# Attention loop regrouped from single-step slots into two-step units on the PE, ACT, DVE and Pool engines

A Trainium2 kernel in raw Bass, reviewed for correctness before it was run.

## The reference

~~~python
import numpy as np
import jax
import jax.numpy as jnp
def _softmax(x, axis=-1):
    return jax.nn.softmax(x, axis=axis)
def _gelu(x):
    return jax.nn.gelu(x, approximate=True)
def _silu(x):
    return jax.nn.silu(x)
def _sigmoid(x):
    return jax.nn.sigmoid(x)
def _layernorm(x, axis=-1, eps=1e-05):
    m = jnp.mean(x, axis=axis, keepdims=True)
    v = jnp.var(x, axis=axis, keepdims=True)
    return (x - m) / jnp.sqrt(v + eps)
def _scatter_add(tgt, idx, src, axis=0):
    return tgt.at[idx].add(src)
def _segment_sum(src, seg, n):
    return jax.ops.segment_sum(src, seg, n)
kernel_name = 'mk_prb_d1_jaxref_r8_7d2ec1'
def setup_inputs(seed: int=0):
    np.random.seed(seed)
    _w = jnp.asarray
    def _L0_attn_setup():
        import jax, jax.numpy as jnp
        import numpy as np
        B, T, C = (2, 256, 256)
        N_HEAD, N_KV, HEAD_DIM = (32, 8, 64)
        REPEATS = N_HEAD // N_KV
        WINDOW = 128
        ROPE_BASE = 10000.0
        def _rope(q, k):
            D = q.shape[-1]
            inv_freq = 1.0 / ROPE_BASE ** (jnp.arange(0, D, 2, dtype=jnp.float32) / D)
            ang = jnp.arange(q.shape[2], dtype=jnp.float32)[:, None] * inv_freq[None, :]
            cos = jnp.concatenate([jnp.cos(ang), jnp.cos(ang)], axis=-1)
            sin = jnp.concatenate([jnp.sin(ang), jnp.sin(ang)], axis=-1)
            def rot_half(x):
                x1, x2 = jnp.split(x, 2, axis=-1)
                return jnp.concatenate([-x2, x1], axis=-1)
            def apply(x):
                return x * cos + rot_half(x) * sin
            return (apply(q), apply(k))
        key = jax.random.key(seed)
        ks = jax.random.split(key, 5)
        s = 0.02
        return {'x': jax.random.normal(ks[0], (B, T, C), jnp.float32), 'Wq': jax.random.normal(ks[1], (C, N_HEAD * HEAD_DIM), jnp.float32) * s, 'Wk': jax.random.normal(ks[2], (C, N_KV * HEAD_DIM), jnp.float32) * s, 'Wv': jax.random.normal(ks[3], (C, N_KV * HEAD_DIM), jnp.float32) * s, 'Wo': jax.random.normal(ks[4], (N_HEAD * HEAD_DIM, C), jnp.float32) * s}
    _L0_attn_in = _L0_attn_setup()
    def _L0_ffn_setup():
        import jax, jax.numpy as jnp
        import numpy as np
        HIDDEN = 256
        INTER = 1024
        SCALE = 64.0
        def fwht(x):
            orig_shape = x.shape
            n = orig_shape[-1]
            x = x.reshape(-1, n)
            h = 1
            while h < n:
                x = x.reshape(-1, n // (2 * h), 2, h)
                a, b = (x[:, :, 0, :], x[:, :, 1, :])
                x = jnp.stack([a + b, a - b], axis=2).reshape(-1, n)
                h *= 2
            return (x / jnp.sqrt(jnp.asarray(n, x.dtype))).reshape(orig_shape)
        key = jax.random.key(seed)
        ks = jax.random.split(key, 8)
        inp = jax.random.normal(ks[0], (4, 256, HIDDEN), dtype=jnp.float32)
        SU_ug = jnp.where(jax.random.bernoulli(ks[1], 0.5, (HIDDEN,)), 1.0, -1.0).astype(jnp.float32)
        SU_dp = jnp.where(jax.random.bernoulli(ks[2], 0.5, (INTER,)), 1.0, -1.0).astype(jnp.float32)
        Wscale_ug = jax.random.uniform(ks[3], (2 * INTER,), jnp.float32, 0.5, 1.5)
        Wscale_dp = jax.random.uniform(ks[4], (HIDDEN,), jnp.float32, 0.5, 1.5)
        W_up = jax.random.normal(ks[5], (INTER, HIDDEN), dtype=jnp.float32) * 0.02
        W_gate = jax.random.normal(ks[6], (INTER, HIDDEN), dtype=jnp.float32) * 0.02
        W_down = jax.random.normal(ks[7], (HIDDEN, INTER), dtype=jnp.float32) * 0.02
        return {'input': inp, 'SU_ug': SU_ug, 'SU_dp': SU_dp, 'Wscale_ug': Wscale_ug, 'Wscale_dp': Wscale_dp, 'W_up': W_up, 'W_gate': W_gate, 'W_down': W_down}
    _L0_ffn_in = _L0_ffn_setup()
    _d = {'L0_attn_x': _L0_attn_in['x'], 'L0_attn_Wq': _L0_attn_in['Wq'], 'L0_attn_Wk': _L0_attn_in['Wk'], 'L0_attn_Wv': _L0_attn_in['Wv'], 'L0_attn_Wo': _L0_attn_in['Wo'], 'L0_ffn_SU_ug': _L0_ffn_in['SU_ug'], 'L0_ffn_SU_dp': _L0_ffn_in['SU_dp'], 'L0_ffn_Wscale_ug': _L0_ffn_in['Wscale_ug'], 'L0_ffn_Wscale_dp': _L0_ffn_in['Wscale_dp'], 'L0_ffn_W_up': _L0_ffn_in['W_up'], 'L0_ffn_W_gate': _L0_ffn_in['W_gate'], 'L0_ffn_W_down': _L0_ffn_in['W_down']}
    _x0 = _d['L0_attn_x']
    _d['L0_attn_x'] = jax.random.normal(jax.random.fold_in(jax.random.key(seed), 1), (8, 512, 256), dtype=_x0.dtype)
    del _x0
    return _d
def reference(L0_attn_x, L0_attn_Wq, L0_attn_Wk, L0_attn_Wv, L0_attn_Wo, L0_ffn_SU_ug, L0_ffn_SU_dp, L0_ffn_Wscale_ug, L0_ffn_Wscale_dp, L0_ffn_W_up, L0_ffn_W_gate, L0_ffn_W_down):
    def _L0_attn_ref(x, Wq, Wk, Wv, Wo):
        import jax, jax.numpy as jnp
        import numpy as np
        B, T, C = (2, 256, 256)
        N_HEAD, N_KV, HEAD_DIM = (32, 8, 64)
        REPEATS = N_HEAD // N_KV
        WINDOW = 128
        ROPE_BASE = 10000.0
        def _rope(q, k):
            D = q.shape[-1]
            inv_freq = 1.0 / ROPE_BASE ** (jnp.arange(0, D, 2, dtype=jnp.float32) / D)
            ang = jnp.arange(q.shape[2], dtype=jnp.float32)[:, None] * inv_freq[None, :]
            cos = jnp.concatenate([jnp.cos(ang), jnp.cos(ang)], axis=-1)
            sin = jnp.concatenate([jnp.sin(ang), jnp.sin(ang)], axis=-1)
            def rot_half(x):
                x1, x2 = jnp.split(x, 2, axis=-1)
                return jnp.concatenate([-x2, x1], axis=-1)
            def apply(x):
                return x * cos + rot_half(x) * sin
            return (apply(q), apply(k))
        Bx, Tx, Cx = x.shape
        q = (x @ Wq).reshape(Bx, Tx, N_HEAD, HEAD_DIM).transpose(0, 2, 1, 3)
        k = (x @ Wk).reshape(Bx, Tx, N_KV, HEAD_DIM).transpose(0, 2, 1, 3)
        v = (x @ Wv).reshape(Bx, Tx, N_KV, HEAD_DIM).transpose(0, 2, 1, 3)
        q, k = _rope(q, k)
        qg = q.reshape(Bx, N_KV, REPEATS, Tx, HEAD_DIM)
        scale = 1.0 / jnp.sqrt(jnp.float32(HEAD_DIM))
        scores = jnp.einsum('bgrtd,bgsd->bgrts', qg, k) * scale
        i = jnp.arange(Tx)[:, None]
        j = jnp.arange(Tx)[None, :]
        allowed = (j <= i) & (i - j < WINDOW)
        scores = jnp.where(allowed, scores, -jnp.inf)
        attn = jax.nn.softmax(scores.astype(jnp.float32), axis=-1).astype(q.dtype)
        out = jnp.einsum('bgrts,bgsd->bgrtd', attn, v)
        out = out.reshape(Bx, N_HEAD, Tx, HEAD_DIM).transpose(0, 2, 1, 3).reshape(Bx, Tx, N_HEAD * HEAD_DIM)
        return out @ Wo
    def _L0_ffn_ref(input, SU_ug, SU_dp, Wscale_ug, Wscale_dp, W_up, W_gate, W_down):
        import jax, jax.numpy as jnp
        import numpy as np
        HIDDEN = 256
        INTER = 1024
        SCALE = 64.0
        def fwht(x):
            orig_shape = x.shape
            n = orig_shape[-1]
            x = x.reshape(-1, n)
            h = 1
            while h < n:
                x = x.reshape(-1, n // (2 * h), 2, h)
                a, b = (x[:, :, 0, :], x[:, :, 1, :])
                x = jnp.stack([a + b, a - b], axis=2).reshape(-1, n)
                h *= 2
            return (x / jnp.sqrt(jnp.asarray(n, x.dtype))).reshape(orig_shape)
        n = SU_ug.shape[0]
        x = input.reshape(-1, n)
        x = fwht(x * SU_ug) / SCALE
        x_up = x @ W_up.T * (Wscale_ug[:INTER] * SCALE)
        x_gate = x @ W_gate.T * (Wscale_ug[INTER:] * SCALE)
        x = jax.nn.silu(x_gate) * x_up
        x = fwht(x * SU_dp) / SCALE
        x = x @ W_down.T * (Wscale_dp * SCALE)
        return x.reshape(input.shape)
    x = L0_attn_x
    xn = _layernorm(x, axis=-1)
    x = x + _L0_attn_ref(xn, L0_attn_Wq, L0_attn_Wk, L0_attn_Wv, L0_attn_Wo) + _L0_ffn_ref(xn, L0_ffn_SU_ug, L0_ffn_SU_dp, L0_ffn_Wscale_ug, L0_ffn_Wscale_dp, L0_ffn_W_up, L0_ffn_W_gate, L0_ffn_W_down)
    return x
_drawn_inputs = setup_inputs
def setup_inputs(seed=0):
    import zlib
    import numpy as np
    out = dict(_drawn_inputs(seed))
    spreads = {}
    factors = {'L0_attn_Wq': 8.0, 'L0_attn_Wk': 8.0, 'L0_ffn_Wscale_ug': 3.958, 'L0_ffn_Wscale_dp': 5.499}
    for name, (base, spread) in spreads.items():
        noise = np.random.default_rng([zlib.crc32(name.encode()), seed]).standard_normal(out[name].shape)
        drawn = base * np.exp(spread * noise) if base else spread * noise
        out[name] = jnp.asarray(drawn.astype(out[name].dtype))
    for name, factor in factors.items():
        out[name] = (out[name] * factor).astype(out[name].dtype)
    return out
~~~

## The kernel before

This version passed the check below.

Parts that the change does not touch are left out, as marked.

~~~python
import concourse.bass as bass
from concourse import mybir
from contextlib import ExitStack
def attention_and_ffn_block(
    nc: bass.Bass,
    x: bass.AP,
    wq: bass.AP,
    wk: bass.AP,
    wv: bass.AP,
    wo: bass.AP,
    su_in: bass.AP,
    su_mid: bass.AP,
    scale_gate_up: bass.AP,
    scale_down: bass.AP,
    w_gate_up: bass.AP,
    w_down: bass.AP,
    cos: bass.AP,
    sin: bass.AP,
    hadamard: bass.AP,
    identity: bass.AP,
    out: bass.AP,
):
# ... lines 23 to 25 left out
    ALU = mybir.AluOpType
    ACT = mybir.ActivationFunctionType
    AX = mybir.AxisListType
    P = 128
    BATCH, T, C = x.shape
    NH, NKV, D = 32, 8, 64
    HALF = D // 2
    REP = NH // NKV
    CT = C // P
    TT = T // P
    F = w_down.shape[0]
    FT = F // P
    STEPS = NKV * TT
    EPS = 1e-5
    MASKED = -3.0e38
    KV_PER_TILE = P // HALF
    SIDES = NKV // KV_PER_TILE
    ROPE_JOBS = [("k", 0), ("q", 0), ("q", 1), ("q", 2), ("q", 3), ("q", 4), ("k", 1), ("q", 5), ("q", 6), ("q", 7)]
    JOBS = len(ROPE_JOBS)
    K_STACKED = 4 * 16
    Q_STACKED = REP * 2 * 16
    def job(kind, n):
        return ROPE_JOBS.index((kind, n))
    NEXT = 1
    LAST_SLOT = STEPS + 2
    ROPE_SLOTS = {("q", 2, 0): (0, 1), ("q", 3, 0): (4, 5), ("q", 4, 0): (6, 8), ("k", 1, 0): (10, 12),
                  ("q", 5, 0): (14, 16), ("q", 6, 0): (18, 20), ("q", 7, 0): (22, 24), ("k", 0, NEXT): (28, 30),
                  ("q", 0, NEXT): (32, 34)}
    NORM_SLOT = 25
    WQ_SPLIT_IN_FFN = {1: 2, 3: 3}
    WQ_SPLIT_SLOT = {4: 4, 9: 5, 12: 6, 20: 7}
    WO_SPLIT_SLOT = {2: 0, 3: 1, **{4 * g + 4: g for g in range(2, NKV)}}
    def rope_jobs(b, n, stage):
        return [(kind, m, b + ahead) for (kind, m, ahead), slots in ROPE_SLOTS.items()
                if slots[stage] == n and b + ahead < BATCH]
    def fillers(b, n):
        found = []
        if 2 <= n < TT:
            found.append(("v", b, 0, n))
        for part in range(2):
            found += [(kind, row, m, part) for kind, m, row in rope_jobs(b, n, part)]
        if n >= TT + 3 and n % TT == 3:
            found.append(("wo", b, n // TT - 1, 0))
        if n >= 2 * TT + 1 and n % TT == 1:
            found.append(("wo", b, n // TT - 2, 1))
        if n == NORM_SLOT + 1 and b + 1 < BATCH:
            found += [("x", b + 1, 0, c) for c in range(CT)]
        return found
    HIDDEN_AFTER = {0: [0, 1], 1: [2, 3], 2: [4, 5], 3: [6, 7]}
    USES = [("x", 0, 0, 0), ("x", 0, 0, 1), ("k", 0, 0, 0), ("k", 0, 0, 1), ("q", 0, 0, 0), ("q", 0, 0, 1)]
    for b in range(BATCH):
        for n in range(4):
            for j in HIDDEN_AFTER[n]:
                if n == 1 and j == HIDDEN_AFTER[n][0]:
                    USES += [("q", b, n, 0), ("gate", b, j, 0), ("q", b, n, 1), ("up", b, j, 0)]
                else:
                    USES += [("gate", b, j, 0), ("up", b, j, 0)]
                if b and not n:
                    USES.append(("wo", b - 1, NKV - 1, j))
        USES += [("v", b, 0, 0), ("v", b, 0, 1)]
        for n in range(LAST_SLOT + 1):
            USES += fillers(b, n)
    USES += [("wo", BATCH - 1, NKV - 1, part) for part in range(2)]
    TURN = {what: u for u, what in enumerate(USES)}
    assert len(TURN) == len(USES)
    def place(*what):
        return TURN[what] % 2, TURN[what] + 1
    def masks_upto(n):
        return n - n // TT
    MASKS = masks_upto(STEPS - 1)
    def stacked(b, g, semaphores, each):
        return semaphores[g % 2], (b * (NKV // 2) + g // 2 + 1) * each
    ctx = ExitStack()
    with ctx:
        def sb(name, shape, dt=fp32):
            return ctx.enter_context(nc.sbuf_tensor(name, shape, dt))
        def sem(name):
            return ctx.enter_context(nc.semaphore(name))
        with ExitStack() as prologue:
            wq_stage = prologue.enter_context(nc.sbuf_tensor("wq_stage", [P, 2, 2, CT, 2 * P], fp32))
            wo_stage = prologue.enter_context(nc.sbuf_tensor("wo_stage", [P, 2, 2, REP // 2, C], fp32))
            kv_stage = prologue.enter_context(nc.sbuf_tensor("kv_stage", [P, 2, CT, NKV * D], fp32))
# ... lines 108 to 115 left out
        wq_split_d = nc.dram_tensor("wq_split_d", [NKV, P, 2, CT, 2 * P], fp32).ap()
        wo_split_d = nc.dram_tensor("wo_split_d", [NKV, P, 2, REP // 2, C], fp32).ap()
# ... lines 118 to 135 left out
        with ExitStack() as prologue:
            gu_stage = prologue.enter_context(nc.sbuf_tensor("gu_stage", [P, CT, 2 * F], fp32))
# ... lines 138 to 162 left out
        S = ctx.enter_context(nc.psum_tensor("S", [P, 2, 2, 2, 2 * P], fp32))
        TR = ctx.enter_context(nc.psum_tensor("TR", [P, REP, P], fp32))
        O = ctx.enter_context(nc.psum_tensor("O", [P, 512], fp32))
        O_half = [O[:, 0:2 * P].rearrange("p (s m q) -> p s m q", s=2, m=2),
                  TR[:, 0:2, :].rearrange("p s (m q) -> p s m q", m=2)]
        PROJ = ctx.enter_context(nc.psum_tensor("PROJ", [P, 2, 512], fp32))
# ... lines 169 to 246 left out
        CONSTS = 5
        @block.sync
        def _(sp):
# ... lines 250 to 299 left out
            for b in range(BATCH):
# ... lines 301 to 322 left out
                stack_q(1)
                if b + 1 < BATCH:
                    wait_apart(sp, "sp", acc_init, b + 1)
                    sp.dma_start(x_in[:, :, :], x[b + 1, :, :].rearrange("(t p) c -> p t c", p=P)
                                 ).then_inc(x_loaded, 16)
                stack_k(1)
                if not b:
                    save_wq(2)
                load_wq(b, 4)
                for n in range(2, NKV):
                    order = (stack_q, stack_k) if n == KV_PER_TILE else (stack_k, stack_q)
                    for stack in order:
                        stack(n)
                    if not b and n == 2:
                        save_wo(0)
                        save_wo(1)
                    if n >= 3:
                        if not b and n >= 5:
                            save_wo(n - 3)
                        load_wo(b, n - 1)
                    m = {2: 5, 3: 6, 5: 7}.get(n)
                    if m:
                        if not b:
                            save_wq(m - 2)
                        load_wq(b, m)
                    if n >= 6:
                        if not b:
                            save_wq(n)
                        if b + 1 < BATCH:
                            load_wq(b + 1, n - 6)
                if not b:
                    save_wo(5)
                load_wo(b, 7)
                if b + 1 < BATCH:
                    if not b:
                        save_wo(6)
                    load_wo(b + 1, 0)
                    if not b:
                        save_wo(7)
                    load_wo(b + 1, 1)
                wait_apart(sp, "sp", wo_added, (b + 1) * 2 * NKV + 2 * NKV)
                sp.dma_start(out[b, :, :].rearrange("(t p) c -> p t c", p=P),
                             acc[:, :, :]).then_inc(out_stored, 16)
            sp.wait_ge(out_stored, 16 * (BATCH + 1))
        @block.gpsimd
        def _(pool):
# ... lines 369 to 372 left out
            nc.gpsimd.affine_select(out=later_key[:, :, :], in_=later_key[:, :, :], compare_op=ALU.is_gt,
                                    fill=0.0, base=0, pattern=[[0, REP], [1, P]],
                                    channel_multiplier=-1).then_inc(const_done, 1)
            pool.wait_ge(const_done, 3)
            nc.gpsimd.tensor_copy(diagonal_key[:, :, :], later_key[:, :, :]).then_inc(const_done, 1)
            pool.wait_ge(const_done, 4)
            nc.gpsimd.memset(diagonal_key[0:P // 2, :, P // 2:P], 0).then_inc(const_done, 1)
            def rotate(row, kind, n):
                if kind == "q" and n >= 2:
                    pool.wait_ge(*stacked(row, n - 2, q_stacked, Q_STACKED))
                elif kind == "q" and row:
                    pool.wait_ge(*stacked(row - 1, NKV + n - 2, q_stacked, Q_STACKED))
                if kind == "k" and (n or row):
# ... lines 386 to 392 left out
                nc.gpsimd.tensor_tensor(y[:, 1, :], prod[:, 2, :], prod[:, 1, :], ALU.add
                                        ).then_inc(rotated, 1)
            rotate(0, "k", 0)
            pool.wait_ge(wd_in, 16)
            for level in range(3):
# ... lines 398 to 407 left out
            for b in range(BATCH):
                def normalise(n):
                    wait_apart(pool, "pool", rinv_done, b * STEPS + n + 1)
                    e = e_sb[:, n % 2, :, :]
                    r = rinv[:, n % 2, :].rearrange("p (r o) -> p r o", o=1).to_broadcast([P, REP, P])
                    nc.gpsimd.tensor_tensor(e, e, r, ALU.mult).then_inc(norm_done, 1)
                def mask(n):
                    wait_apart(pool, "pool", t_copied, b * STEPS + n + 1)
                    if n >= 4:
                        pool.wait_ge(pv_done, b * STEPS + n - 3)
                    nc.gpsimd.affine_select(out=p_cur[:, n % 4, :, :], in_=pt_sb[:, n % 4, :, :], compare_op=ALU.is_ge,
                                            fill=0.0, base=0, pattern=[[0, REP], [1, P]],
                                            channel_multiplier=-1).then_inc(p_masked, 1)
                def value_step(i):
                    pool.wait_ge(v_done, b * TT + i + 1)
                    nc.gpsimd.tensor_tensor(v_step[:, i - 1, :], v_sb[:, i, :], v_sb[:, i - 1, :], ALU.subtract
                                            ).then_inc(v_stepped, 1)
                if not b:
                    rotate(b, "q", 0)
                pool.wait_ge(x_loaded, b * 16 + 16)
                wait_apart(pool, "pool", out_stored, b * 16 + 16)
                nc.gpsimd.tensor_copy(acc[:, :, :], x_in[:, :, :]).then_inc(acc_init, 1)
                rotate(b, "q", 1)
                for n in range(LAST_SLOT + 1):
                    if 1 <= n <= STEPS:
                        normalise(n - 1)
                    if 2 <= n <= STEPS + 1 and (n - 2) % TT:
                        mask(n - 2)
                    if n in (0, 3, 4):
                        value_step(max(n - 1, 1))
                    for kind, m, row in rope_jobs(b, n, 1):
                        rotate(row, kind, m)
        @block.scalar
        def _(act):
            act.dma_start(ident[:, :], identity).then_inc(ident_in, 16)
            act.dma_start(had[:, :, :], hadamard.rearrange("s p n -> p s n")).then_inc(consts_in, 16)
            act.dma_start(su_in_sb[:, :], su_in).then_inc(consts_in, 16)
            act.dma_start(su_mid_sb[:, :], su_mid).then_inc(consts_in, 16)
            act.dma_start(rope_sb[:, 0, :], cos).then_inc(consts_in, 16)
            act.dma_start(rope_sb[:, 1, :], sin).then_inc(consts_in, 16)
            def deviation(row):
                act.wait_ge(var_done, row + 1)
                nc.scalar.activation(std[:, :], var_eps[:, :], ACT.Sqrt).then_inc(std_done, 1)
            def load_table(function):
                nc.scalar.activation(spare[:, :], ident[:, 0:1], function)
            def x_high(row, c):
                bank, filled = place("x", row, 0, c)
                act.wait_ge(proj_ready, filled)
                nc.scalar.activation(xt_p[0][:, c, :], PROJ[:, bank, :], ACT.Copy).then_inc(xt_hi_done, 1)
            def wq_high(m):
                act.wait_ge(wq_raw[m % 2], 16 * (m // 2 + 1))
                nc.scalar.activation(wq_ring[:, m % 2, 0, :, :], wq_stage[:, m % 2, 1, :, :], ACT.Copy, scale=D ** -0.5
                                     ).then_inc(wq_hi_done, 1)
            def wo_high(g):
                act.wait_ge(wo_raw[g % 2], 16 * (g // 2 + 1))
                nc.scalar.activation(wo_ring[:, g % 2, 0, :, :], wo_stage[:, g % 2, 1, :, :], ACT.Copy
# ... lines 464 to 466 left out
            nc.scalar.activation(wk_p[0][:, :, :], kv_stage[:, 0, :, :], ACT.Copy).then_inc(w_hi, 1)
            x_high(0, 0)
            x_high(0, 1)
            wq_high(0)
            for n in range(CT * 4):
                k, c = divmod(n, CT)
                act.wait_ge(fold_scaled, n + 1)
                nc.scalar.activation(wgu_p[0][:, c, k * 512:(k + 1) * 512], folded[:, n % 2, :], ACT.Copy
                                     ).then_inc(fold_hi, 1)
            wq_high(1)
            act.wait_ge(wv_in, 16)
            nc.scalar.activation(wv_p[0][:, :, :], kv_stage[:, 1, :, :], ACT.Copy).then_inc(w_hi, 1)
# ... lines 479 to 482 left out
            for b in range(BATCH):
# ... lines 484 to 487 left out
                def silu(j):
# ... lines 489 to 492 left out
                    nc.scalar.activation(silu_sb, PROJ[:, bank, :], ACT.Silu).then_inc(silu_done, 1)
                def exps(n):
                    act.wait_ge(max_done, b * STEPS + n + 1)
                    for r in range(REP):
# ... lines 497 to 499 left out
                    last.then_inc(exp_done, 1)
                def t_copy(n):
                    act.wait_ge(t_ready, b * STEPS + n + 1)
                    if n >= 4:
                        act.wait_ge(pv_done, b * STEPS + n - 3)
                    nc.scalar.activation(pt_sb[:, n % 4, :, :], TR[:, :, :], ACT.Copy).then_inc(t_copied, 1)
                def o_copy(pair):
                    i = 2 * pair % TT
                    act.wait_ge(pv_done, b * STEPS + 2 * pair + 2)
                    for a in range(2):
                        last = nc.scalar.activation(o_half(0, i, a), O_half[a].rearrange("p s m q -> p m s q"), ACT.Copy)
# ... lines 511 to 518 left out
                h_high(0)
                if not b:
                    for n in range(FT // 2):
                        wd_high(n)
                for n in range(1, 4):
                    hidden = HIDDEN_AFTER[n]
                    for j in hidden:
                        silu(j)
                        h_high(j - 1)
                    if not b and n in WQ_SPLIT_IN_FFN:
                        wq_high(WQ_SPLIT_IN_FFN[n])
                h_high(FT - 1)
                if b + 1 < BATCH:
                    deviation(b + 1)
                load_table(ACT.Exp)
                v_copy(0)
                v_copy(1)
                for n in range(LAST_SLOT + 1):
                    for kind, row, m, part in fillers(b, n):
                        if kind == "v":
                            v_copy(part)
                        elif kind == "x" and part == 0:
                            x_high(row, part)
                    if 2 <= n <= STEPS + 1:
                        t_copy(n - 2)
                    if n < STEPS:
                        exps(n)
                    if n == STEPS - 1 and b + 1 < BATCH:
                        load_table(ACT.Silu)
                    for kind, row, m, part in fillers(b, n):
                        if kind == "x" and part == 1:
                            x_high(row, part)
                    if n >= 4 and n % 2 == 0:
                        o_copy((n - 4) // 2)
                    if not b and n in WQ_SPLIT_SLOT:
                        wq_high(WQ_SPLIT_SLOT[n])
                    if not b and n in WO_SPLIT_SLOT:
                        wo_high(WO_SPLIT_SLOT[n])
        @block.vector
        def _(dve):
            def low(dst, full, high):
                return nc.vector.tensor_tensor(dst, full, high.bitcast(fp32), ALU.subtract)
            def low_scaled(dst, full, high):
                return nc.vector.scalar_tensor_tensor(out=dst, in0=full, scalar=D ** -0.5, in1=high.bitcast(fp32),
                                                      op0=ALU.mult, op1=ALU.subtract)
            dve.sem_inc(wo_added, 2 * NKV)
            def row_stats(row):
                dve.wait_ge(x_loaded, row * 16 + 16)
                for t in range(TT):
                    last = nc.vector.bn_stats(stats[:, t, :], x_in[:, t, :])
                last.then_inc(stats_done, 1)
                wait_apart(dve, "dve", stats_done, row + 1)
                for t in range(TT):
# ... lines 572 to 574 left out
                nc.vector.tensor_scalar(var_eps[:, :], moments[:, :, 1], EPS, None, ALU.add).then_inc(var_done, 1)
            def row_rstd(row):
                dve.wait_ge(std_done, row + 1)
                nc.vector.reciprocal(rstd[:, :], std[:, :]).then_inc(rstd_done, 1)
            def row_normalised(row):
                dve.wait_ge(rstd_done, row + 1)
                for t in range(TT):
                    nc.vector.tensor_scalar(xn[:, t, :], x_in[:, t, :], moments[:, t, 0:1], rstd[:, t:t + 1],
                                            ALU.subtract, ALU.mult).then_inc(xn_done, 1)
            def x_low(row, c):
                bank, _ = place("x", row, 0, c)
                dve.wait_ge(xt_hi_done, row * CT + c + 1)
                low(xt_p[1][:, c, :], PROJ[:, bank, :], xt_p[0][:, c, :]).then_inc(xt_done, 1)
            def products(row, kind, n, part):
                j = job(kind, n)
                bank, filled = place(kind, row, n, part)
# ... lines 591 to 594 left out
                nc.vector.tensor_tensor(prod[:, 2 * part:2 * part + 2, :], both, rope_sb[:, :, :], ALU.mult
                                        ).then_inc(prod_done, 1)
            def o_low(row, pair):
                i = 2 * pair % TT
                dve.wait_ge(o_copied, (row * STEPS) // 2 + pair + 1)
                for a in range(2):
                    last = low(o_half(1, i, a), O_half[a].rearrange("p s m q -> p m s q"), o_half(0, i, a))
                last.then_inc(o_split, 1)
            def wq_low(m):
                dve.wait_ge(wq_hi_done, m + 1)
                low_scaled(wq_ring[:, m % 2, 1, :, :], wq_stage[:, m % 2, 1, :, :], wq_ring[:, m % 2, 0, :, :]
                           ).then_inc(wq_split, 1)
            def wo_low(g):
                dve.wait_ge(wo_hi_done, g + 1)
                low(wo_ring[:, g % 2, 1, :, :], wo_stage[:, g % 2, 1, :, :], wo_ring[:, g % 2, 0, :, :]
                    ).then_inc(wo_split, 1)
            def wo_add(row, g, part):
                bank, filled = place("wo", row, g, part)
                k = 2 * g + part
                dve.wait_ge(proj_ready, filled)
# ... lines 615 to 619 left out
            row_stats(0)
            row_rstd(0)
            row_normalised(0)
            dve.wait_ge(w_hi, 1)
            low(wk_p[1][:, :, :], kv_stage[:, 0, :, :], wk_p[0][:, :, :]).then_inc(w_lo, 1)
            for c in range(CT):
                x_low(0, c)
            wq_low(0)
            dve.wait_ge(consts_in, CONSTS * 16)
            products(0, "k", 0, 0)
            products(0, "k", 0, 1)
            nc.vector.tensor_scalar(su_in_sb[:, :], su_in_sb[:, :], float(C) ** -0.5, None, ALU.mult).then_inc(su_done, 1)
            nc.vector.tensor_scalar(su_mid_sb[:, :], su_mid_sb[:, :], float(F) ** -0.5, None, ALU.mult).then_inc(su_done, 1)
# ... lines 633 to 644 left out
            for n in range(CT * 4):
# ... lines 646 to 651 left out
                if n == 3:
                    products(0, "q", 0, 0)
                    products(0, "q", 0, 1)
            wq_low(1)
            dve.wait_ge(w_hi, 2)
            low(wv_p[1][:, :, :], kv_stage[:, 1, :, :], wv_p[0][:, :, :]).then_inc(w_lo, 1)
# ... lines 658 to 668 left out
            for b in range(BATCH):
# ... lines 670 to 678 left out
                def h_low(j):
                    dve.wait_ge(h_hi_done, b * FT + j + 1)
                    low(h_p[1][j % 2], h_sb[j % 2], h_p[0][j % 2]).then_inc(h_split, 1)
                def fold(n):
                    wait_apart(dve, "dve", s_ready, b * STEPS + n + 1)
                    own = s_heads(n, 1)
# ... lines 685 to 693 left out
                    dve.wait_ge(s_folded, b * STEPS + n + 1)
                    nc.vector.tensor_reduce(negmax[:, n % 2, :], own, axis=AX.X, op=ALU.max, negate=True
                                            ).then_inc(max_done, 1)
                def inverse_sum(n):
                    dve.wait_ge(exp_done, b * STEPS + n + 1)
                    nc.vector.reciprocal(rinv[:, n % 2, :], rowsum[:, n % 2, :]).then_inc(rinv_done, 1)
                for j in HIDDEN_AFTER[0]:
                    hidden(j)
                    if b:
                        if not j:
                            o_low(b - 1, STEPS // 2 - 1)
                        wo_add(b - 1, NKV - 1, j)
                if not b:
                    for n in range(FT // 2):
                        wd_scale(n)
                    for n in range(FT // 2):
                        wd_low(n)
                for n in range(1, 4):
                    if n == 1:
                        products(b, "q", n, 0)
                        products(b, "q", n, 1)
                    js = HIDDEN_AFTER[n]
                    hidden(js[0])
                    for j in js[1:]:
                        hidden(j)
                    if not b and n in WQ_SPLIT_IN_FFN:
                        wq_low(WQ_SPLIT_IN_FFN[n])
                h_low(FT - 1)
                if b + 1 < BATCH:
                    row_stats(b + 1)
                dve.wait_ge(down_done, (b + 1) * FT)
                dve.wait_ge(acc_init, b + 1)
                nc.vector.tensor_tensor(acc[:, :, :], S4[:, :, 0:C], acc[:, :, :], ALU.add).then_inc(ffn_added, 1)
                dve.wait_ge(ffn_added, b + 1)
                def value_mix(i):
                    dve.wait_ge(v_done, b * TT + i + 1)
                    HP = P // 2
                    nc.vector.tensor_copy(v_mix[0:HP, i - 1, :], v_sb[0:HP, i, :])
                    nc.vector.tensor_copy(v_mix[HP:P, i - 1, :], v_sb[HP:P, i - 1, :]).then_inc(v_mixed, 1)
                for n in range(LAST_SLOT + 1):
                    if n >= 5 and n % 2:
                        o_low(b, (n - 5) // 2)
                    if n < STEPS:
                        fold(n)
                    if 1 <= n <= STEPS:
                        inverse_sum(n - 1)
                    if n in (0, 3, 4):
                        value_mix(max(n - 1, 1))
                    if not b and n in WQ_SPLIT_SLOT:
                        wq_low(WQ_SPLIT_SLOT[n])
                    if not b and n in WO_SPLIT_SLOT:
                        wo_low(WO_SPLIT_SLOT[n])
                    if n == 1 and b + 1 < BATCH:
                        row_rstd(b + 1)
                    if n == NORM_SLOT and b + 1 < BATCH:
                        row_normalised(b + 1)
                    for kind, row, m, part in fillers(b, n):
                        if kind == "wo":
                            wo_add(row, m, part)
                        elif kind == "x":
                            x_low(row, part)
                        elif kind != "v":
                            products(row, kind, m, part)
            o_low(BATCH - 1, STEPS // 2 - 1)
            for part in range(2):
                wo_add(BATCH - 1, NKV - 1, part)
        @block.tensor
        def _(pe):
            def three(dst, lhs, rhs, first=True, last=True):
                nc.tensor.matmul(dst, lhs[0], rhs[0], start=first, stop=False)
                nc.tensor.matmul(dst, lhs[0], rhs[1], start=False, stop=False)
                return nc.tensor.matmul(dst, lhs[1], rhs[0], start=False, stop=last)
            def has_read(u):
                what, row, n, part = USES[u]
                if what == "wo":
                    return wo_added, (row + 1) * 2 * NKV + 2 * n + part + 1
                if what == "x":
                    return xt_done, row * CT + part + 1
# ... lines 772 to 789 left out
            def project(row, kind, n, part):
                dst = bank(kind, row, n, part)
                pe.wait_ge(xt_done, row * CT + CT)
                if kind == "q":
                    u = row * NKV + n
                    w, col = [wq_ring[:, n % 2, a, :, :] for a in range(2)], part * P
                    if not row:
                        pe.wait_ge(wq_split, n + 1)
                    else:
# ... lines 799 to 805 left out
            def project_out(row, g, part):
                dst = bank("wo", row, g, part)
                pe.wait_ge(o_split, (row * STEPS + TT * g) // 2 + part + 1)
                if not row:
                    pe.wait_ge(wo_split, g + 1)
                else:
# ... lines 812 to 840 left out
            for b in range(BATCH):
                def values(i):
                    dst = bank("v", b, 0, i)
                    if not b:
                        pe.wait_ge(w_lo, 2)
                    for c in range(CT):
# ... lines 847 to 849 left out
                def hidden(name, j):
                    col = (2 * j + (name == "up")) * P
                    dst = bank(name, b, j, 0)
                    if not b:
                        pe.wait_ge(fold_lo, CT * (j // 2 + 1))
                    for c in range(CT):
# ... lines 856 to 858 left out
                def down(j):
                    pe.wait_ge(h_split, b * FT + j + 1)
                    if not b and j % 2 == 0:
                        pe.wait_ge(wd_done, j // 2 + 1)
                    for t in range(TT):
# ... lines 864 to 866 left out
                def scores(n):
# ... lines 868 to 873 left out
                    HP = P // 2
# ... lines 875 to 878 left out
                        for a, col, block, blocks in pieces:
                            for half in range(2):
                                rows = slice(half * D, (half + 1) * D)
                                dst = S[a * HP:(a + 1) * HP, n % 2, half, slot, :].rearrange("p (c k) -> p c k", c=4)
                                at = col // HP
                                step = 2 if blocks == 2 and a == 0 else 1
                                last = nc.tensor.matmul(dst[:, at:at + (blocks - 1) * step + 1:step, :],
                                                        q_stack[rows, g % 2, slot, i * P + a * HP:i * P + (a + 1) * HP],
                                                        k_stack[rows, g % 2, block * HP:(block + blocks) * HP],
                                                        start=True, stop=True)
                    last.then_inc(s_ready, 1)
                def transposes(n):
                    pe.wait_ge(norm_done, b * STEPS + n + 1)
                    if n >= 1:
                        pe.wait_ge(t_copied, b * STEPS + n)
                    if n >= 3 and n % 2:
                        pe.wait_ge(o_split, (b * STEPS + n - 3) // 2 + 1)
                    for r in range(REP):
                        last = nc.tensor.transpose(TR[:, r, :], e_sb[:, n % 2, r, :], ident[:, :])
                    last.then_inc(t_ready, 1)
                def values_mixed(pair):
                    HP = P // 2
                    pe.wait_ge(t_copied, b * STEPS + min(2 * pair + 3, STEPS))
                    pe.wait_ge(v_done, b * TT + min(2 * pair + 2, TT))
                    pe.wait_ge(v_mixed, b * (TT - 1) + min(2 * pair + 1, TT - 1))
                    if pair:
                        pe.wait_ge(o_split, b * STEPS // 2 + pair)
                    for s in range(2):
                        g, i = divmod(2 * pair + s, TT)
                        heads = slice(g * D, (g + 1) * D)
                        for a in range(2):
                            v = v_mix[:, i - 1, heads] if i and a else v_sb[:, max(i - 1, 0), heads]
                            for odd in range(2):
                                last = nc.tensor.matmul(O_half[a][odd * D:(odd + 1) * D, s, :, :], v,
                                                        pt_sb[:, (2 * pair + s) % 4, odd:REP:2, a * HP:(a + 1) * HP],
                                                        start=s == 0, stop=False)
                    pe.wait_ge(v_stepped, b * (TT - 1) + min(2 * pair + 1, TT - 1))
                    for s in range(2):
                        g, i = divmod(2 * pair + s, TT)
                        heads = slice(g * D, (g + 1) * D)
                        if i:
                            pe.wait_ge(p_masked, b * MASKS + masks_upto(2 * pair + s))
                            for odd in range(2):
                                for a in range(2):
                                    half = slice(a * HP, (a + 1) * HP)
                                    last = nc.tensor.matmul(O_half[a][odd * D:(odd + 1) * D, s, :, :],
                                                            v_step[half, i - 1, heads], p_cur[half, (2 * pair + s) % 4, odd:REP:2, half],
                                                            start=False, stop=s == 1)
                    last.then_inc(pv_done, 2)
                for n in range(4):
                    for j in HIDDEN_AFTER[n]:
                        alternate = n == 1 and j == HIDDEN_AFTER[n][0]
                        for part, name in enumerate(("gate", "up")):
                            if alternate:
                                project(b, "q", n, part)
                            hidden(name, j)
                        if b and not n:
                            project_out(b - 1, NKV - 1, j)
                        if j >= 2:
                            down(j - 2)
                    if not b and not n:
                        down_weights()
                down(FT - 2)
                values(0)
                down(FT - 1)
                values(1)
                pe.wait_ge(ffn_added, b + 1)
                for n in range(LAST_SLOT + 1):
                    if n < STEPS:
                        scores(n)
                    if 2 <= n <= STEPS + 1 and n % 2 == 0:
                        transposes(n - 2)
                    for kind, row, m, part in fillers(b, n):
                        if kind == "wo":
                            project_out(row, m, part)
                        elif kind == "x":
                            transposed_x(row, part)
                        elif kind == "v":
                            values(part)
                        else:
                            project(row, kind, m, part)
                    if 2 <= n <= STEPS + 1 and n % 2:
                        transposes(n - 2)
                    if n >= 4 and n % 2 == 0:
                        values_mixed((n - 4) // 2)
            for part in range(2):
                project_out(BATCH - 1, NKV - 1, part)
def kernel(**inputs):
    import numpy as np
    import concourse.bacc as bacc
    from concourse.bass_utils import run_bass_kernel_spmd
    a = {k: np.asarray(v) for k, v in inputs.items()}
    NH, NKV, D, T = 32, 8, 64, 512
    C = a["L0_attn_x"].shape[2]
    F = a["L0_ffn_W_down"].shape[1]
    H, REP, FT = D // 2, NH // NKV, F // 128
    wq = a["L0_attn_Wq"].reshape(C, NKV, REP, 2, H).transpose(0, 1, 3, 2, 4).reshape(C, NH * D)
    wk = a["L0_attn_Wk"].reshape(C, NKV // 4, 4, 2, H).transpose(0, 1, 3, 2, 4).reshape(C, NKV * D)
    gate_up = np.stack([a["L0_ffn_W_gate"].reshape(FT, 128, C), a["L0_ffn_W_up"].reshape(FT, 128, C)], axis=1)
    gate_up = gate_up.reshape(2 * F, C).T
# ... lines 979 to 983 left out
    cos = np.tile(np.cos(angle).astype(f4).T, (4, 1))
    sin = np.tile(np.sin(angle).astype(f4).T, (4, 1))
# ... lines 986 to 988 left out
    named = {
        "x": a["L0_attn_x"], "wq": wq, "wk": wk, "wv": a["L0_attn_Wv"], "wo": a["L0_attn_Wo"],
        "su_in": a["L0_ffn_SU_ug"].reshape(-1, 128).T, "su_mid": a["L0_ffn_SU_dp"].reshape(-1, 128).T, "scale_gate_up": scale_gate_up,
        "scale_down": a["L0_ffn_Wscale_dp"].reshape(1, C), "w_gate_up": gate_up, "w_down": a["L0_ffn_W_down"].T,
# ... lines 993 to 997 left out
    for name, v in named.items():
        v = np.ascontiguousarray(v)
        arrays[name] = v
        args.append(nc.dram_tensor(name, v.shape, mybir.dt.from_np(v.dtype), kind="ExternalInput").ap())
    shape = a["L0_attn_x"].shape
    args.append(nc.dram_tensor("out", shape, mybir.dt.float32, kind="ExternalOutput").ap())
# ... lines 1004 to 1007 left out
~~~

## The change

The attention loop used to advance one step per slot on every engine, over 35 slots. The change pairs the steps into 17 units. Each unit issues both score matmuls up front, folds both maxima together, interleaves the two transposes with the projection fillers, and ends with the value product of the pair just transposed. Value products thus follow their own transposes directly, and the TR bank is guarded by `o_split` on even steps. The next row's `("q", 0, NEXT)` job moves to slots `(32, 33)` so that everything fits in 34 slots.

~~~diff
--- before.py
+++ after.py
@@ -46,12 +46,12 @@
     Q_STACKED = REP * 2 * 16
     def job(kind, n):
         return ROPE_JOBS.index((kind, n))
     NEXT = 1
-    LAST_SLOT = STEPS + 2
+    UNITS = STEPS // 2 + 1
     ROPE_SLOTS = {("q", 2, 0): (0, 1), ("q", 3, 0): (4, 5), ("q", 4, 0): (6, 8), ("k", 1, 0): (10, 12),
                   ("q", 5, 0): (14, 16), ("q", 6, 0): (18, 20), ("q", 7, 0): (22, 24), ("k", 0, NEXT): (28, 30),
-                  ("q", 0, NEXT): (32, 34)}
+                  ("q", 0, NEXT): (32, 33)}
     NORM_SLOT = 25
     WQ_SPLIT_IN_FFN = {1: 2, 3: 3}
     WQ_SPLIT_SLOT = {4: 4, 9: 5, 12: 6, 20: 7}
     WO_SPLIT_SLOT = {2: 0, 3: 1, **{4 * g + 4: g for g in range(2, NKV)}}
@@ -82,9 +82,9 @@
                     USES += [("gate", b, j, 0), ("up", b, j, 0)]
                 if b and not n:
                     USES.append(("wo", b - 1, NKV - 1, j))
         USES += [("v", b, 0, 0), ("v", b, 0, 1)]
-        for n in range(LAST_SLOT + 1):
+        for n in range(2 * UNITS):
             USES += fillers(b, n)
     USES += [("wo", BATCH - 1, NKV - 1, part) for part in range(2)]
     TURN = {what: u for u, what in enumerate(USES)}
     assert len(TURN) == len(USES)
@@ -427,15 +427,22 @@
                 pool.wait_ge(x_loaded, b * 16 + 16)
                 wait_apart(pool, "pool", out_stored, b * 16 + 16)
                 nc.gpsimd.tensor_copy(acc[:, :, :], x_in[:, :, :]).then_inc(acc_init, 1)
                 rotate(b, "q", 1)
-                for n in range(LAST_SLOT + 1):
-                    if 1 <= n <= STEPS:
-                        normalise(n - 1)
-                    if 2 <= n <= STEPS + 1 and (n - 2) % TT:
-                        mask(n - 2)
-                    if n in (0, 3, 4):
-                        value_step(max(n - 1, 1))
+                for u in range(UNITS):
+                    if u:
+                        normalise(2 * u - 1)
+                    for n in (2 * u - 2, 2 * u - 1):
+                        for kind, m, row in rope_jobs(b, n, 1):
+                            rotate(row, kind, m)
+                    for n in (2 * u - 2, 2 * u - 1):
+                        if n >= 0 and n % TT:
+                            mask(n)
+                    if u < UNITS - 1:
+                        normalise(2 * u)
+                    if u < TT - 1:
+                        value_step(u + 1)
+                for n in (2 * UNITS - 2, 2 * UNITS - 1):
                     for kind, m, row in rope_jobs(b, n, 1):
                         rotate(row, kind, m)
         @block.scalar
         def _(act):
@@ -532,29 +539,34 @@
                     deviation(b + 1)
                 load_table(ACT.Exp)
                 v_copy(0)
                 v_copy(1)
-                for n in range(LAST_SLOT + 1):
+                def read_fillers(n):
                     for kind, row, m, part in fillers(b, n):
                         if kind == "v":
                             v_copy(part)
-                        elif kind == "x" and part == 0:
+                        elif kind == "x":
                             x_high(row, part)
-                    if 2 <= n <= STEPS + 1:
-                        t_copy(n - 2)
-                    if n < STEPS:
-                        exps(n)
-                    if n == STEPS - 1 and b + 1 < BATCH:
+                for u in range(UNITS):
+                    if u:
+                        t_copy(2 * u - 2)
+                    if u < UNITS - 1:
+                        exps(2 * u)
+                    read_fillers(2 * u)
+                    if u:
+                        t_copy(2 * u - 1)
+                    if u < UNITS - 1:
+                        exps(2 * u + 1)
+                    if u == UNITS - 2 and b + 1 < BATCH:
                         load_table(ACT.Silu)
-                    for kind, row, m, part in fillers(b, n):
-                        if kind == "x" and part == 1:
-                            x_high(row, part)
-                    if n >= 4 and n % 2 == 0:
-                        o_copy((n - 4) // 2)
-                    if not b and n in WQ_SPLIT_SLOT:
-                        wq_high(WQ_SPLIT_SLOT[n])
-                    if not b and n in WO_SPLIT_SLOT:
-                        wo_high(WO_SPLIT_SLOT[n])
+                    read_fillers(2 * u + 1)
+                    if u:
+                        o_copy(u - 1)
+                    for n in (2 * u, 2 * u + 1):
+                        if not b and n in WQ_SPLIT_SLOT:
+                            wq_high(WQ_SPLIT_SLOT[n])
+                        if not b and n in WO_SPLIT_SLOT:
+                            wo_high(WO_SPLIT_SLOT[n])
         @block.vector
         def _(dve):
             def low(dst, full, high):
                 return nc.vector.tensor_tensor(dst, full, high.bitcast(fp32), ALU.subtract)
@@ -729,32 +741,36 @@
                     dve.wait_ge(v_done, b * TT + i + 1)
                     HP = P // 2
                     nc.vector.tensor_copy(v_mix[0:HP, i - 1, :], v_sb[0:HP, i, :])
                     nc.vector.tensor_copy(v_mix[HP:P, i - 1, :], v_sb[HP:P, i - 1, :]).then_inc(v_mixed, 1)
-                for n in range(LAST_SLOT + 1):
-                    if n >= 5 and n % 2:
-                        o_low(b, (n - 5) // 2)
-                    if n < STEPS:
-                        fold(n)
-                    if 1 <= n <= STEPS:
-                        inverse_sum(n - 1)
-                    if n in (0, 3, 4):
-                        value_mix(max(n - 1, 1))
-                    if not b and n in WQ_SPLIT_SLOT:
-                        wq_low(WQ_SPLIT_SLOT[n])
-                    if not b and n in WO_SPLIT_SLOT:
-                        wo_low(WO_SPLIT_SLOT[n])
-                    if n == 1 and b + 1 < BATCH:
-                        row_rstd(b + 1)
-                    if n == NORM_SLOT and b + 1 < BATCH:
-                        row_normalised(b + 1)
-                    for kind, row, m, part in fillers(b, n):
-                        if kind == "wo":
-                            wo_add(row, m, part)
-                        elif kind == "x":
-                            x_low(row, part)
-                        elif kind != "v":
-                            products(row, kind, m, part)
+                for u in range(UNITS):
+                    if u:
+                        inverse_sum(2 * u - 1)
+                    if u >= 2:
+                        o_low(b, u - 2)
+                    if u < UNITS - 1:
+                        fold(2 * u)
+                        fold(2 * u + 1)
+                    if u < TT - 1:
+                        value_mix(u + 1)
+                    if u < UNITS - 1:
+                        inverse_sum(2 * u)
+                    for n in (2 * u, 2 * u + 1):
+                        if not b and n in WQ_SPLIT_SLOT:
+                            wq_low(WQ_SPLIT_SLOT[n])
+                        if not b and n in WO_SPLIT_SLOT:
+                            wo_low(WO_SPLIT_SLOT[n])
+                        if n == 1 and b + 1 < BATCH:
+                            row_rstd(b + 1)
+                        if n == NORM_SLOT and b + 1 < BATCH:
+                            row_normalised(b + 1)
+                        for kind, row, m, part in fillers(b, n):
+                            if kind == "wo":
+                                wo_add(row, m, part)
+                            elif kind == "x":
+                                x_low(row, part)
+                            elif kind != "v":
+                                products(row, kind, m, part)
             o_low(BATCH - 1, STEPS // 2 - 1)
             for part in range(2):
                 wo_add(BATCH - 1, NKV - 1, part)
         @block.tensor
@@ -890,16 +906,16 @@
                 def transposes(n):
                     pe.wait_ge(norm_done, b * STEPS + n + 1)
                     if n >= 1:
                         pe.wait_ge(t_copied, b * STEPS + n)
-                    if n >= 3 and n % 2:
-                        pe.wait_ge(o_split, (b * STEPS + n - 3) // 2 + 1)
+                    if n >= 2 and n % 2 == 0:
+                        pe.wait_ge(o_split, (b * STEPS + n) // 2)
                     for r in range(REP):
                         last = nc.tensor.transpose(TR[:, r, :], e_sb[:, n % 2, r, :], ident[:, :])
                     last.then_inc(t_ready, 1)
                 def values_mixed(pair):
                     HP = P // 2
-                    pe.wait_ge(t_copied, b * STEPS + min(2 * pair + 3, STEPS))
+                    pe.wait_ge(t_copied, b * STEPS + 2 * pair + 2)
                     pe.wait_ge(v_done, b * TT + min(2 * pair + 2, TT))
                     pe.wait_ge(v_mixed, b * (TT - 1) + min(2 * pair + 1, TT - 1))
                     if pair:
                         pe.wait_ge(o_split, b * STEPS // 2 + pair)
@@ -942,13 +958,9 @@
                 values(0)
                 down(FT - 1)
                 values(1)
                 pe.wait_ge(ffn_added, b + 1)
-                for n in range(LAST_SLOT + 1):
-                    if n < STEPS:
-                        scores(n)
-                    if 2 <= n <= STEPS + 1 and n % 2 == 0:
-                        transposes(n - 2)
+                def fill(n):
                     for kind, row, m, part in fillers(b, n):
                         if kind == "wo":
                             project_out(row, m, part)
                         elif kind == "x":
@@ -956,12 +968,20 @@
                         elif kind == "v":
                             values(part)
                         else:
                             project(row, kind, m, part)
-                    if 2 <= n <= STEPS + 1 and n % 2:
-                        transposes(n - 2)
-                    if n >= 4 and n % 2 == 0:
-                        values_mixed((n - 4) // 2)
+                for u in range(UNITS):
+                    if u < UNITS - 1:
+                        scores(2 * u)
+                        scores(2 * u + 1)
+                    if u:
+                        transposes(2 * u - 2)
+                    fill(2 * u)
+                    if u:
+                        transposes(2 * u - 1)
+                    fill(2 * u + 1)
+                    if u:
+                        values_mixed(u - 1)
             for part in range(2):
                 project_out(BATCH - 1, NKV - 1, part)
 def kernel(**inputs):
     import numpy as np
~~~

## The check

The check is the build for the chip, then a run in the instruction-level simulator with its race detector on. The run must end, and the outputs must be finite and agree with the reference within bounds. The ways it can end:

A. it passes
B. a data race: two accesses to the same memory (SBUF, PSUM or DRAM) that nothing orders, a PSUM bank conflict among them
C. a semaphore race: a wait that different increments can meet, or an increment or clear that is not ordered with a wait and can change what the wait sees
D. deadlock or hang: instructions wait on each other for ever, whether the build finds the cycle, the simulator stops, or the run times out
E. NaN or inf turns up in an output or on the way
F. wrong values: finite, but they differ from the reference by more than the check allows
G. a read of memory that was never written or still holds another tile's data, or an access out of bounds
H. the build refuses the kernel: no space, an operand or instruction that the hardware rules do not allow, or a check of the builder such as low-precision accumulation
I. the chip stops the program with an error

## The review, before the run

Sizes: BATCH 8, TT 4, STEPS 32, UNITS 17, so slots run 0..33. Some waits (`bank`, `scores`, part of `products`) are not shown. They are taken to guard the previous use of the same buffer.

**Checked and found safe**
- `e_sb[n % 2]`: `t_copy(2u-2)` precedes `exps(2u)`, and `t_copy(2u-1)` precedes `exps(2u+1)`.
- `rowsum`, `rinv`: `inverse_sum(2u-1)` precedes `fold(2u+1)`, and `inverse_sum(2u-2)` precedes `fold(2u)`. `rinv` reuse is ordered through `exps(n)` after transposes(n-2) after normalise(n-2).
- TR bank: `values_mixed(u-1)` waits for `t_copied` to reach 2u. `transposes(2u)` waits for `o_split` to reach 16b+u, which is `o_low(u-1)`. For n=0 of a later row, `project_out(b-1, 7, 1)` has already waited for 16b.
- `pt_sb`, `p_cur`: slots are reused only after `pv_done` reaches n-3, and pair counts of 2 satisfy that.
- `o_half`: `project_out(g,0)` runs in unit 2g+3, before the `values_mixed(2g+2)` that releases the overwriting `o_copy`. Part 1 is alike in unit 2g+4.
- `value_mix` and `value_step` run for i=1,2,3 in units 0..2, which matches the `v_mixed` and `v_stepped` waits.
- Rotation: each job is rotated one unit after its second product, in time for its scores (k1 in unit 7, scores(16) in unit 8).
- Numerics: the same matmuls run with the same start flags.

**Least trusted: split work and fillers sharing a unit**

On ACT, `wq_high` and `wo_high` now come at the end of the unit, after `o_copy(u-1)`. That copy waits for `values_mixed(u-1)`, which PE issues after both `fill(2u)` and `fill(2u+1)`. On DVE, `wq_low` and `wo_low` wait for those copies and stand before the reads of their own slot's fillers.

In a split unit, therefore, no PE fill may need a PROJ bank that DVE frees later in that same unit. PROJ has two banks (`TURN[what] % 2`), so two fills per unit are safe and a third is not.

Fills per unit: all have two except unit 13 (x0, x1, wo 5/0) and unit 16.
- Unit 13 covers slots 26 and 27, which hold no split. DVE reaches `x_low` freely.
- Unit 16 covers slots 32 and 33. Slot 32 gives `("q", 1, 0, 0)`. Slot 33 gives `("q", 1, 0, 1)`, because of the new `(32, 33)`, and then `("wo", 0, 6, 1)`.
- `WO_SPLIT_SLOT` contains `4 * g + 4` = 32 for g=7, so unit 16 has a split in row 0.

Tracing row 0, unit 16:
- PE: transposes(30), project q part 0, transposes(31), project q part 1, then `project_out(0, 6, 1)`. Its turn is two after q part 0, so it shares that bank and must wait for `products(1, "q", 0, 0)`. `values_mixed(15)` stands behind it.
- DVE: `inverse_sum(31)`, `o_low(0, 14)`, then at n=32 `wo_low(7)`, which does `dve.wait_ge(wo_hi_done, g + 1)`, that is 8. `products(1, "q", 0, 0)` stands behind it.
- ACT: t_copy(30), t_copy(31), then `o_copy(15)` waiting for `pv_done` to reach 32. `wo_high(7)`, the eighth increment of `wo_hi_done`, stands behind it.

ACT waits for PE, PE for DVE and DVE for ACT. No other engine supplies any of the three increments, so the cycle closes.

The earlier version had q part 0 at slot 32, the wo fill at 33 and q part 1 at 34. Its slot 32 `o_copy(14)` needed only the single fill of slot 32, whose bank had been freed at slot 30.

The other split units (1, 2, 4, 6, 8, 10, 12, 14) hold two fills each, whose banks were freed in earlier units. Later rows do no splits. The stop therefore comes at the end of row 0, and nothing before it looks unordered.

Chances: A 5%, B 4%, C 1%, D 87%, E 0.5%, F 1%, G 1%, H 0.3%, I 0.2%.

Forecast: D.

## The result

The version deadlocked.

~~~text
DeadlockException: Deadlock detected!
simulate(): machine quiescent with 12 timeline(s) still parked — deadlock:
  core 0 I-12022: parked on SemWait { wait: SyncWait { sync_type: semaphore, id: 145, ant_name: Some("prod_done"), wait_mode: sem_ge_imm, wait_value: Some(23), wait_reg: None }, receive_overhead_ns: 12 }
  core 0 I-2029: parked on SemWait { wait: SyncWait { sync_type: semaphore, id: 145, ant_name: Some("prod_done"), wait_mode: sem_ge_imm, wait_value: Some(24), wait_reg: None }, receive_overhead_ns: 35 }
  core 0 I-2030: parked on DeviceAcquire { device: Engine { engine: Pool, component: WAIT_STAGE }, role: OTHER, parts: DeviceParts { mask: 65535, mode: 0 } }
  core 0 I-2033: parked on DeviceAcquire { device: Engine { engine: Pool, component: WAIT_STAGE }, role: OTHER, parts: DeviceParts { mask: 65535, mode: 0 } }
  core 0 I-324: parked on SemWait { wait: SyncWait { sync_type: semaphore, id: 173, ant_name: Some("wo_added"), wait_mode: sem_ge_imm, wait_value: Some(30), wait_reg: None }, receive_overhead_ns: 0 }
  core 0 I-4140: parked on SemWait { wait: SyncWait { sync_type: semaphore, id: 170, ant_name: Some("pv_done"), wait_mode: sem_ge_imm, wait_value: Some(32), wait_reg: None }, receive_overhead_ns: 8 }
  core 0 I-4141: parked on DeviceAcquire { device: Engine { engine: Activation, component: WAIT_STAGE }, role: OTHER, parts: DeviceParts { mask: 65535, mode: 0 } }
  core 0 I-4143: parked on DeviceAcquire { device: Engine { engine: Activation, component: WAIT_STAGE }, role: OTHER, parts: DeviceParts { mask: 65535, mode: 0 } }
  core 0 I-4145: parked on DeviceAcquire { device: Engine { engine: Activation, component: WAIT_STAGE }, role: OTHER, parts: DeviceParts { mask: 65535, mode: 0 } }
  core 0 I-4147: parked on DeviceAcquire { device: Engine { engine: Activation, component: WAIT_STAGE }, role: OTHER, parts: DeviceParts { mask: 65535, mode: 0 } }
  core 0 I-7232: parked on SemWait { wait: SyncWait { sync_type: semaphore, id: 114, ant_name: Some("wo_hi_done"), wait_mode: sem_ge_imm, wait_value: Some(8), wait_reg: None }, receive_overhead_ns: 7 }
  core 0 I-7234: parked on DeviceAcquire { device: Engine { engine: DVE, component: WAIT_STAGE }, role: OTHER, parts: DeviceParts { mask: 65535, mode: 0 } }
  Core 0: DVE waits for ACT, ACT waits for PE, PE waits for DVE.
  Core 0: DVE is stuck at I-7232 (TensorTensor, kernel.py:572): wo_hi_done (Sem114) is 7 and must be >= 8. ACT I-4143 (Activation, kernel.py:470) would add 1, but comes 2 instructions after I-4140, where ACT is stuck.
[cut]
~~~

## The repair

A later version passed the same check. Against the failing version:

~~~diff
--- before.py
+++ after.py
@@ -749,33 +749,34 @@
                         o_low(b, u - 2)
                     if u < UNITS - 1:
                         fold(2 * u)
                         fold(2 * u + 1)
                     if u < TT - 1:
                         value_mix(u + 1)
                     if u < UNITS - 1:
                         inverse_sum(2 * u)
                     for n in (2 * u, 2 * u + 1):
-                        if not b and n in WQ_SPLIT_SLOT:
-                            wq_low(WQ_SPLIT_SLOT[n])
-                        if not b and n in WO_SPLIT_SLOT:
-                            wo_low(WO_SPLIT_SLOT[n])
                         if n == 1 and b + 1 < BATCH:
                             row_rstd(b + 1)
                         if n == NORM_SLOT and b + 1 < BATCH:
                             row_normalised(b + 1)
                         for kind, row, m, part in fillers(b, n):
                             if kind == "wo":
                                 wo_add(row, m, part)
                             elif kind == "x":
                                 x_low(row, part)
                             elif kind != "v":
                                 products(row, kind, m, part)
+                    for n in (2 * u, 2 * u + 1):
+                        if not b and n in WQ_SPLIT_SLOT:
+                            wq_low(WQ_SPLIT_SLOT[n])
+                        if not b and n in WO_SPLIT_SLOT:
+                            wo_low(WO_SPLIT_SLOT[n])
             o_low(BATCH - 1, STEPS // 2 - 1)
             for part in range(2):
                 wo_add(BATCH - 1, NKV - 1, part)
         @block.tensor
         def _(pe):
             def three(dst, lhs, rhs, first=True, last=True):
                 nc.tensor.matmul(dst, lhs[0], rhs[0], start=first, stop=False)
                 nc.tensor.matmul(dst, lhs[0], rhs[1], start=False, stop=False)
                 return nc.tensor.matmul(dst, lhs[1], rhs[0], start=False, stop=last)
~~~

## Which parts matter

Each of these was run through the same check:

- only the part of the repair at lines 758 to 761 (from `if not b and n in WQ_SPLIT_SLOT:`) of the failing version: deadlocked, as before
- only the part of the repair at lines 773 to 773 (from `o_low(BATCH - 1, STEPS // 2 - 1)`) of the failing version: failed with a data race ("RaceCondition: Single-core race (core 0) / READ(wo_stage) without proper synchronization with prior op WRITE(wo_ring) which is DVE instruction #103, but this READ is only synchronized with DVE instructions through #99. / Prior Instruction I-6883 : DVE TensorTensor wait:S[wo_hi_done]>=1 out=[dt.float32r@wo_ring_set+512:[[2048, 128], [1, 512]]] in=[dt.float32@wo_stage_set+512:[[2048, 128], [1, 512]], dt.float32@wo_ring_set:[[2048, 128], [1, 512]]] op=AluOpType.subtract  update:S[wo_split]++1")

## Why

The deadlock closes in row 0, unit 16, which covers slots 32 and 33. It needs the call orders of three engines together.

**Code order in that unit**
- DVE: the unit's `for n in (2 * u, 2 * u + 1):` loop first reaches `wo_low(WO_SPLIT_SLOT[n])` at n=32, which is g=7 because `4 * g + 4` is 32. Behind it stand the filler reads, starting with `products(1, "q", 0, 0)`.
- ACT: `o_copy(u - 1)`, which is `o_copy(15)`. Behind it stands `wo_high(7)`.
- PE: `fill(32)` projects q part 0. `fill(33)` projects q part 1 and then `project_out(0, 6, 1)`. Behind that stands `values_mixed(15)`.

**The waits**
- `wo_low(7)` waits for `wo_hi_done` to reach 8. The tool reports 7, and the missing increment is the ACT instruction at kernel.py:470.
- `o_copy(15)` waits for `pv_done` to reach 0 + 2·15 + 2 = 32. That is parked instruction I-4140. Only `values_mixed(15)` can supply it.
- The three fills of the unit take turns t, t+1 and t+2. `place` gives `TURN[what] % 2`, so `project_out(0, 6, 1)` reuses the bank of q part 0. It must wait until DVE has read that part.
- Row 0 has ten jobs of two products each, which makes 20 increments of `prod_done`. Row 1's k0 makes 22, and its q0 part 0 is the 23rd. I-12022 waits for exactly 23. The body of `bank` is left out, but the number fits.

So DVE waits for ACT, ACT for PE and PE for DVE, as the tool prints.

**Two ingredients in the change**
- The slot pair moved from `(32, 34)` to `(32, 33)`. This puts three fills into unit 16 over two banks.
- ACT's split copies stand behind an `o_copy`, as before, but that `o_copy` now waits for a `values_mixed` that PE issues after the fills of both slots of the unit, while DVE's splits stayed ahead of their own slot's filler reads.

No run separates the two. The only other unit with three fills is 13, and it holds no split.

The other parked entries hang off this cycle. The `prod_done` wait for 24 is row 1 q0 part 1, which fits Pool's rotation. The `wo_added` wait for 30 is 16 + 2·6 + 1 + 1, the addition of (0, 6, 1); which instruction I-324 is cannot be seen.

**The repair** moves DVE's `wq_low` and `wo_low` into a second loop behind the unit's filler reads. `products(1, "q", 0, 0)` then runs first and `prod_done` reaches 23. `project_out(0, 6, 1)` and `values_mixed(15)` follow, then `o_copy(15)` and `wo_high(7)`, and `wo_low(7)` comes last. The circular wait is gone, so this is a cure. No fill of a split unit needs that unit's own split: q4 is split in unit 2 and first projected in unit 3, and wo g is split in unit 2g+2 and first used in unit 2g+3 (for g from 2 to 6; wo 7 is first used after the row's loop).

**The two parts run alone** are the halves of this one move.
- Removing the old calls (lines 758 to 761) also deadlocked. By the code, `wq_split` then stays at 4, while `project(0, "q", 4, 0)` in unit 3 waits for 5; `wo_split` likewise stays at 0, while `project_out(0, 0, 0)` waits for 1. Its message is not printed, but with `wo_low(7)` gone it cannot be the same cycle.
- Adding the second loop alone runs every split in the attention loop twice. The race names the write of the `wo_low` that waits for `wo_hi_done` >= 1, which is `wo_low(0)` in unit 1. The printed offsets suggest that the low half lies over the staged raw values, so a second `wo_low(0)` would read what the first wrote. The reader is not shown. That run says nothing about unit 16.

Putting ACT's split copies ahead of `o_copy(u - 1)` should also break the cycle: not run.

## On a chip

It would hang a chip too: the three engines run independent instruction streams, and each would wait for a semaphore increment that stands behind another engine's wait. The Trainium skill's page "Debugging Trainium Hangs" lists an unsatisfiable set of semaphore waits among the causes of kernel-level hangs. That this kernel does so on hardware was not run.

## The review in hindsight

The review was right in letter, place and cycle. The deciding step was stating the rule "no PE fill may need a PROJ bank that DVE frees later in that same unit" for units that hold a split, and then counting fills per unit. The count left units 13 and 16, and `WO_SPLIT_SLOT` singled out 16.

The numbers it predicted are those the tool printed: `wo_hi_done` to reach 8 on DVE, and `pv_done` to reach 32 on ACT. It also named the PE wait on `products(1, "q", 0, 0)`, which appears as `prod_done` at 23.

It rested on an assumption about `bank`, whose body is left out, and said so at the start. No real flaw shows.

## What to carry to other kernels

When slots are merged into larger units, recount for each unit how many uses of a ring or bank set fall inside it. Once the uses exceed the banks, one engine must free a bank within the unit, and nothing ahead of that release may wait on work that stands behind the blocked use. Write the calls of the unit in order for each engine, the last unit and first-row extras included, and follow each wait to its increment. A fix that moves a call is one edit: here neither the removal nor the insertion passed by itself.
